# A change to a kernel

A Trainium2 kernel in raw Bass. Each change is traced through the code before it is run; then its result is given, and at the end why.

## The inputs

The reference program's inputs, by name, type and shape:

~~~text
x: float32 [16, 256, 256]
ctx_1024: float32 [16, 77, 256]
L0_xattn_sa_norm_w: float32 [256]
L0_xattn_sa_wq: float32 [256, 256]
L0_xattn_sa_wk: float32 [256, 256]
L0_xattn_sa_wv: float32 [256, 256]
L0_xattn_sa_wo: float32 [256, 256]
L0_xattn_ca_norm_w: float32 [256]
L0_xattn_ca_wq: float32 [256, 256]
L0_xattn_ca_wk: float32 [256, 256]
L0_xattn_ca_wv: float32 [256, 256]
L0_xattn_ca_wo: float32 [256, 256]
L0_xattn_mlp_norm_w: float32 [256]
L0_xattn_w_gate: float32 [256, 1024]
L0_xattn_w_up: float32 [256, 1024]
L0_xattn_w_down: float32 [1024, 256]
L1_xattn_norm1_w: float32 [256]
L1_xattn_norm1_b: float32 [256]
L1_xattn_norm2_w: float32 [256]
L1_xattn_norm2_b: float32 [256]
L1_xattn_norm3_w: float32 [256]
L1_xattn_norm3_b: float32 [256]
L1_xattn_gamma1: float32 [256]
L1_xattn_gamma2: float32 [256]
L1_xattn_fc1_w: float32 [4, 256]
L1_xattn_fc1_b: float32 [4]
L1_xattn_fc2_w: float32 [256, 4]
L1_xattn_fc2_b: float32 [256]
~~~

## The kernel

This version passes the check below. Parts that the changes do not touch are left out, as marked.

~~~python
from contextlib import ExitStack
import concourse.bass as bass
from concourse import mybir
F32 = mybir.dt.float32
F32R = mybir.dt.float32r
ALU = mybir.AluOpType
ACT = mybir.ActivationFunctionType
AX_X = mybir.AxisListType.X
P = 128
B, T, D = 16, 256, 256
SKV = 77
SKV2 = SKV + 1
NH, HD = 16, 16
INNER = 1024
FC = 4
C = D // P
QT = T // P
M = INNER // P
PAIRS = 4
RMS_EPS = 1e-6
LN_EPS = 1e-5
HEAD_SCALE = HD ** -0.5
L1_SCALE = D ** -0.5
PARTS = ((0, 0), (0, 1), (1, 0))
ATTN_W = ["sa_wq", "sa_wk", "sa_wv", "sa_wo", "ca_wq", "ca_wk", "ca_wv", "ca_wo"]
ROWS = ["n1w", "n1b", "n2w", "n2b", "n3w", "n3b", "g1", "g2"]
PREPARE = ("norm", "xn", "T", "qk", "v", "pack")
L1_KINDS = ("lnstat", "lncen", "out", "nFT", "sc", "pT", "h4", "f2", "nCT", "s2", "p2T", "pv2")
ITERATION = [
    ("norm", "mlp"), ("S", "sa", 0), ("lnstat", "nf"), ("xn", "mlp"), ("S", "sa", 1), ("lncen", "nf"), ("T", "mlp"), ("S", "sa", 2), ("nFT",),
    ("gu", 0), ("S", "sa", 3), ("maxsplit", "sa", 0), ("gu", 1), ("S", "sa", 4), ("maxT", "sa", 0), ("dnp", 0), ("S", "sa", 5), ("E", "sa", 0), ("sc",),
    ("gu", 2), ("E", "sa", 1), ("S", "sa", 6), ("dnp", 1), ("E", "sa", 2), ("pv", "sa", 0), ("S", "sa", 7), ("maxsplit", "sa", 1), ("pT",), ("gu", 3),
    ("E", "sa", 3), ("maxT", "sa", 1), ("dnp", 2), ("pv", "sa", 1), ("at", "sa", 0), ("h4",), ("gu", 4), ("E", "sa", 4), ("E", "sa", 5), ("dnp", 3),
    ("f2",), ("E", "sa", 6), ("pv", "sa", 2), ("gu", 5), ("lnstat", "nc"), ("E", "sa", 7), ("dnp", 4), ("lnstat", "nx"), ("pv", "sa", 3), ("at", "sa", 1),
    ("lncen", "nc"), ("gu", 6), ("dnp", 5), ("nCT",), ("wo", "sa"),
    ("norm", "ca"), ("cT", "ca"), ("gu", 7), ("dnp", 6), ("s2",), ("xn", "ca"), ("T", "ca"), ("dnp", 7), ("dn",), ("p2T",), ("qk", "ca"), ("v", "ca"), ("pv2",), ("out",),
    ("pack", "ca", 0), ("norm", "sa"), ("pack", "ca", 1), ("lncen", "nx"), ("xn", "sa"), ("S", "ca", 0), ("T", "sa"), ("S", "ca", 1), ("maxsplit", "ca", 0), ("qk", "sa"),
    ("S", "ca", 2), ("maxT", "ca", 0), ("S", "ca", 3), ("maxsplit", "ca", 1), ("E", "ca", 0), ("nXT",), ("maxT", "ca", 1), ("E", "ca", 1),
    ("E", "ca", 2), ("pv", "ca", 0), ("at", "ca", 0), ("E", "ca", 3), ("pv", "ca", 1), ("at", "ca", 1), ("v", "sa"), ("pack", "sa", 0), ("wo", "ca"),
    ("pack", "sa", 1),
]
LAG = 2
def track(step):
    if step[-1] in ("mlp", "nx") or step[0] in ("gu", "dnp", "dn", "nXT"):
        return -1
    if step[0] in L1_KINDS:
        return -LAG
    return 1 if step[0] in PREPARE and step[1] == "sa" else 0
def fills_of(step):
    if step[0] == "T" and step[1] == "mlp":
        return [], ["mT"]
    if step[0] in ("T", "qk", "v", "wo", "cT"):
        return [(step[1], step[0])], []
    if step[0] in ("S", "E", "maxT"):
# ... lines 55 to 61 left out
A_FILLS = [f for step in ITERATION for f in fills_of(step)[0]]
M_FILLS = [f for step in ITERATION for f in fills_of(step)[1]]
A_AHEAD = [track(step) for step in ITERATION for f in fills_of(step)[0]]
M_AHEAD = [track(step) for step in ITERATION for f in fills_of(step)[1]]
class Signal:
    def __init__(self, sem, per):
        self.sem, self.per = sem, per
    def at(self, n, j):
        return n * self.per + j
def not_first(n):
    return not isinstance(n, int) or n > 0
def build(nc, x, ctx, w, vecs, norm_w, fc1t, fc1b, fc2t, fc2b, out):
    st = ExitStack()
    with st:
        def sb(name, shape, dt=F32):
            return st.enter_context(nc.sbuf_tensor(name, shape, dt))
        def sem(name):
            return st.enter_context(nc.semaphore(name))
        def sig(name, per):
            return Signal(sem(name), per)
        wt = {n: [sb(f"{n}_{p}", [P, C, D], F32R) for p in ("hi", "lo")] for n in ATTN_W}
        for n in ("gate", "up"):
            wt[n] = [sb(f"{n}_{p}", [P, C, INNER], F32R) for p in ("hi", "lo")]
        wt["down"] = [sb(f"down_{p}", [P, M, D], F32R) for p in ("hi", "lo")]
        W_ORDER = ATTN_W + ["gate", "up", "down"]
        normw = sb("normw", [P, 3, C])
        NORM_AT = {"sa": 0, "ca": 1, "mlp": 2}
# ... lines 89 to 102 left out
        ms = {t: sb(f"{t}_meansq", [P, QT]) for t in NORM_AT}
# ... lines 104 to 106 left out
        hT_a = [sb(f"hT_a_{p}", [P, C, T], F32R) for p in ("hi", "lo")]
        hT_m = [sb(f"hT_m_{p}", [P, C, T], F32R) for p in ("hi", "lo")]
        cT = [sb(f"cT_{p}", [P, C, SKV2], F32R) for p in ("hi", "lo")]
        qT = [sb(f"qT_{p}", [P, C, T], F32R) for p in ("hi", "lo")]
        kT = [sb(f"kT_{p}", [P, C, T], F32R) for p in ("hi", "lo")]
        qpk = sb("qpk", [P, 2 * PAIRS, T], F32R)
        kpk = sb("kpk", [P, 2, 2 * PAIRS, T], F32R)
        vz = sb("vz", [P, QT, NH, 32])
        GRANULES = 2
# ... lines 116 to 119 left out
        at = xn_a
        atT = [sb(f"atT_{p}", [P, C, T], F32R) for p in ("hi", "lo")]
        hid = sb("hid", [P, 2, T])
        HID = 3
        hidT = [sb(f"hidT_{p}", [P, HID, T], F32R) for p in ("hi", "lo")]
# ... lines 125 to 130 left out
        nFT = nCT = p2T = buf[4]
        o_sb = sb("o_sb", [P, QT, D])
        row_of = lambda k: buf[k // QT][0:1, k % QT, :]
        LN = {"nf": (P, QT, 2), "nx": (SKV, 1, 0), "nc": (P, QT, 4)}
        NRM = {"nf": nF, "nx": ctx_l, "nc": nC}
# ... lines 136 to 139 left out
        nXT = sb("nXT", [P, C, SKV])
# ... lines 141 to 145 left out
        lpT = sb("lpT", [SKV, T])
# ... lines 147 to 153 left out
        ring = [st.enter_context(nc.psum_tensor(f"ring{i}", [P, 2, 512], F32)) for i in range(2)]
        down_ps = st.enter_context(nc.psum_tensor("down_ps", [P, QT, D], F32))
        od = st.enter_context(nc.psum_tensor("od", [P, 2, T], F32))
        mring = [st.enter_context(nc.psum_tensor(f"mring{i}", [P, 512], F32)) for i in range(2)]
        s_w = {n: sem(f"w_loaded_{n}") for n in W_ORDER}
        s_small = sem("small_loaded")
        N_SMALL = 5 + len(ROWS) // QT
# ... lines 161 to 171 left out
        S = {}
# ... lines 173 to 193 left out
        STAGE_COL = [512 * k for k in range(8)] + [0, 2048, 0]
        STAGE_AFTER = [0] * 8 + [4, 8, 9]
        def stage_of(k):
            cols = 512 if k < len(ATTN_W) else 2048
            return probs[:].rearrange("p g i h t -> p (g i h t)")[:, STAGE_COL[k]:STAGE_COL[k] + cols]
# ... lines 199 to 211 left out
        def ring_tile(name):
            return ring[A_FILLS.index(name) % 2]
        def mring_tile(name):
            return mring[M_FILLS.index(name) % 2]
        SPLIT = {t: (hT_m if t == "mlp" else hT_a) for t in NORM_AT}
        XN = {"sa": xn_a, "ca": xn_a, "mlp": xn_m}
        NORM_SRC = {"sa": x_sb, "ca": h1, "mlp": h2}
        def wait_norm_source(eng, tag, n):
            if tag == "sa":
                eng.wait_ge(x_in.sem, x_in.at(n, 16))
            else:
                eng.wait_ge(S[{"ca": "sa", "mlp": "ca"}[tag], "res"].sem, S[{"ca": "sa", "mlp": "ca"}[tag], "res"].at(n, 1))
        def norm_tile(tag):
            return mring_tile("mT") if tag == "mlp" else ring_tile((tag, "T"))[:, 0, :]
        def pair_head(k, tag):
            return (k // 4, k % 4, 1) if tag == "sa" else (k // 2, 2 * (k % 2), 2)
        def shifted_at(k, tag):
            tiles = QT if tag == "sa" else 1
            return k // (2 * tiles), (k // 2) % tiles, 2 * (k % 2), k // 2
        def granule(g, tag):
            return probs[:, g % GRANULES]
        def run(eng, todo):
            def one(it):
                for step in ITERATION:
                    f, n = todo.get(step[0]), it + track(step)
                    if f and (not isinstance(n, int) or 0 <= n < B):
                        f(n, *step[1:])
            for it in range(-1, LAG + 1):
                one(it)
            with eng.Fori(LAG + 1, B - 1) as it:
                one(it)
            for it in range(B - 1, B + LAG):
                one(it)
        block = st.enter_context(nc.Block())
        @block.sync
        def _(sp):
            x_v = x.rearrange("b (q p) d -> b p q d", p=P)
            o_v = out.rearrange("b (q p) d -> b p q d", p=P)
            sp.dma_start(x_sb[:], x_v[0]).then_inc(x_in.sem, 16)
            sp.dma_start(normw[:].rearrange("p n c -> p (n c)"), norm_w).then_inc(s_small, 16)
            for k in range(0, len(ROWS), QT):
                sp.dma_start(buf[k // QT][0:1, :, :], vecs[k:k + QT, :].rearrange("(o n) d -> o n d", o=1)).then_inc(s_small, 16)
            sp.dma_start(fc1t_sb[:], fc1t.rearrange("(c p) h -> p c h", p=P)).then_inc(s_small, 16)
            sp.dma_start(fc1b_sb[:], fc1b.rearrange("(h o) -> h o", o=1)).then_inc(s_small, 16)
            sp.dma_start(fc2_sb[0:FC, :], fc2t).then_inc(s_small, 16)
            sp.dma_start(fc2_sb[FC:FC + 1, :], fc2b.rearrange("(o d) -> o d", o=1)).then_inc(s_small, 16)
            for k, n in enumerate(W_ORDER):
                if STAGE_AFTER[k]:
                    sp.wait_ge(s_wlo, STAGE_AFTER[k])
                sp.dma_start(stage_of(k).rearrange("p (c n) -> p c n", n=w[n].shape[1]),
                             w[n].rearrange("(c p) n -> p c n", p=P)).then_inc(s_w[n], 16)
            sp.dma_start(ctx_sb[:], ctx[0]).then_inc(c_in.sem, 16)
            def load_x(n, *_):
                if not_first(n):
                    sp.wait_ge(S["sa", "res"].sem, S["sa", "res"].at(n - 1, 1))
                sp.dma_start(x_sb[:], x_v[n]).then_inc(x_in.sem, 16)
                if not_first(n):
                    sp.wait_ge(S["cTmm"].sem, S["cTmm"].at(n - 1, 1))
                sp.dma_start(ctx_sb[:], ctx[n]).then_inc(c_in.sem, 16)
            def load_ctx_l(n):
                if not_first(n):
                    sp.wait_ge(S["nXTmm"].sem, S["nXTmm"].at(n - 1, 1))
                sp.dma_start(ctx_l[:, 0, :], ctx[n]).then_inc(cl_in.sem, 16)
            def store(n):
                sp.wait_ge(S["o"].sem, S["o"].at(n, QT))
                sp.dma_start(o_v[n], o_sb[:]).then_inc(stored.sem, 16)
            def iteration(it):
                if not isinstance(it, int) or 0 <= it - 1 < B:
                    load_ctx_l(it - 1)
                if not isinstance(it, int) or 0 <= it < B - 1:
                    load_x(it + 1)
                if not isinstance(it, int) or 0 <= it - LAG < B:
                    store(it - LAG)
            for it in range(LAG + 1):
                iteration(it)
            with sp.Fori(LAG + 1, B - 1) as it:
                iteration(it)
            for it in range(B - 1, B + LAG):
                iteration(it)
            sp.wait_ge(stored.sem, stored.at(B - 1, 16))
        @block.gpsimd
        def _(pool):
            nc.gpsimd.memset(ident[:], 0.0).then_inc(s_cz, 1)
            nc.gpsimd.memset(sel[:].bitcast(F32), 0.0).then_inc(s_cz, 1)
            nc.gpsimd.memset(key_sel[:], 0.0).then_inc(s_cz, 1)
            pool.wait_ge(s_cz, 3)
            nc.gpsimd.affine_select(out=ident[:], in_=ident[:], compare_op=ALU.not_equal, fill=1.0, base=0,
                                    pattern=[[-1, P]], channel_multiplier=1).then_inc(s_cset, 1)
            for kind, r0, step in ((0, 1, 2), (1, 2, 0), (2, 1, 1), (3, 3, 0)):
                for i in range(PAIRS):
                    v = sel[:, kind, i, :].rearrange("p (h r d) -> p h r d", h=2, r=4)[:, :, r0:r0 + step + 1:max(step, 1), :]
                    nc.gpsimd.affine_select(out=v, in_=v.bitcast(F32), compare_op=ALU.not_equal, fill=1.0, base=-32 * i,
                                            pattern=[[-16, 2], [0, 2 if step else 1], [-1, 16]], channel_multiplier=1).then_inc(s_cset, 1)
            for part, base in enumerate((0, 8, 64 + 1, 64 + 8 + 1)):
                if part:
                    pool.wait_ge(s_cset, 1 + 4 * PAIRS + part)
                nc.gpsimd.affine_select(out=key_sel[:], in_=key_sel[:], compare_op=ALU.not_equal, fill=1.0,
                                        base=-base, pattern=[[-2, PAIRS]], channel_multiplier=1).then_inc(s_cset, 1)
            def norm(n, tag):
                pool.wait_ge(S[tag, "ms"].sem, S[tag, "ms"].at(n, 1))
                nc.gpsimd.tensor_tensor(rstd[tag][:], ms[tag][:], half_neg[:], ALU.pow).then_inc(S[tag, "rstd"].sem, 1)
            def normalised(n, tag, c):
                pool.wait_ge(S[tag, "athi"].sem, S[tag, "athi"].at(n, c + 1))
                nc.gpsimd.tensor_tensor(atT[1][:, c, :], at[:, c, :], atT[0][:, c, :].bitcast(F32), ALU.subtract).then_inc(S[tag, "atlo"].sem, 1)
            def gu(n, m):
                pool.wait_ge(S["hidhi"].sem, S["hidhi"].at(n, m + 1))
                nc.gpsimd.tensor_tensor(hidT[1][:, m % HID, :], hid[:, m % 2, :], hidT[0][:, m % HID, :].bitcast(F32), ALU.subtract).then_inc(S["hidlo"].sem, 1)
            def lnstat(n, tag):
                r, tiles, _ = LN[tag]
                pool.wait_ge(S[tag, "ve"].sem, S[tag, "ve"].at(n, 1))
                nc.gpsimd.tensor_tensor(rs[tag][:], ve[tag][:], half_neg[0:r, 0:tiles], ALU.pow).then_inc(S[tag, "rs"].sem, 1)
            def lncen(n, tag):
                r, tiles, at_row = LN[tag]
                for q in range(tiles):
                    pool.wait_ge(S[tag, "cen"].sem, S[tag, "cen"].at(n, q + 1))
                    nc.gpsimd.tensor_tensor(NRM[tag][:, q, :], NRM[tag][:, q, :], bc[0:r, at_row, :], ALU.mult).then_inc(S[tag, "scl"].sem, 1)
                for q in range(tiles):
                    pool.wait_ge(S[tag, "scl"].sem, S[tag, "scl"].at(n, q + 1))
                    nc.gpsimd.tensor_tensor(NRM[tag][:, q, :], NRM[tag][:, q, :], bc[0:r, at_row + 1, :], ALU.add).then_inc(S[tag, "nrm"].sem, 1)
            def out_(n):
                for q in range(QT):
                    pool.wait_ge(S["t1"].sem, S["t1"].at(n, q + 1))
                    nc.gpsimd.tensor_tensor(t1[:, q, :], t1[:, q, :], cross[:, q, :], ALU.add).then_inc(S["t2"].sem, 1)
                for q in range(QT):
                    pool.wait_ge(S["t2"].sem, S["t2"].at(n, q + 1))
                    nc.gpsimd.tensor_tensor(t1[:, q, :], t1[:, q, :], bc[:, 7, :], ALU.mult).then_inc(S["t3"].sem, 1)
                if not_first(n):
                    pool.wait_ge(stored.sem, stored.at(n - 1, 16))
                for q in range(QT):
                    pool.wait_ge(S["t3"].sem, S["t3"].at(n, q + 1))
                    nc.gpsimd.tensor_tensor(o_sb[:, q, :], t1[:, q, :], nF[:, q, :], ALU.add).then_inc(S["o"].sem, 1)
            pool.wait_ge(s_bc, 2)
            pool.wait_ge(s_vset, 1)
            run(pool, {"norm": norm, "at": normalised, "gu": gu, "lnstat": lnstat, "lncen": lncen, "out": out_})
        @block.scalar
        def _(act):
            for k, n in enumerate(W_ORDER):
                act.wait_ge(s_w[n], 16)
                nc.scalar.activation(wt[n][0][:].rearrange("p c n -> p (c n)"), stage_of(k), ACT.Copy).then_inc(s_whi, 1)
            act.wait_ge(s_bcmm, 1)
            for b in range(2):
                nc.scalar.activation(bc[:, 4 * b:4 * b + 4, :], ring[b][:].rearrange("p b (r d) -> p (b r) d", d=D), ACT.Copy).then_inc(s_bc, 1)
            act.wait_ge(s_small, 16 * N_SMALL)
            act.wait_ge(s_wlo, len(W_ORDER))
            def norm(n, tag):
                wait_norm_source(act, tag, n)
                for q in range(QT):
                    nc.scalar.activation(XN[tag][:, q, :], NORM_SRC[tag][:, q, :], ACT.Square,
                                         accum_out=ss[tag][:, q:q + 1]).then_inc(S[tag, "ss"].sem, 1)
            def transposed(n, tag):
                act.wait_ge(S[tag, "T"].sem, S[tag, "T"].at(n, 1))
                ps = norm_tile(tag)
                for c in range(C):
                    nc.scalar.activation(SPLIT[tag][0][:, c, :], ps[:, c * T:(c + 1) * T], ACT.Copy,
                                         scale=normw[:, NORM_AT[tag], c:c + 1]).then_inc(S[tag, "hi"].sem, 1)
            def ctx_transposed(n, tag):
                act.wait_ge(S["cTmm"].sem, S["cTmm"].at(n, 1))
                ps = ring_tile(("ca", "cT"))[:, 0, 0:C * SKV].rearrange("p (c t) -> p c t", c=C)
                nc.scalar.activation(cT[0][:, :, 0:SKV], ps, ACT.Copy).then_inc(S["cThi"].sem, 1)
            def qk(n, tag):
                act.wait_ge(S[tag, "qkmm"].sem, S[tag, "qkmm"].at(n, 1))
                ps = ring_tile((tag, "qk"))
                kw = T if tag == "sa" else SKV2
                nc.scalar.activation(qT[0][:], ps[:, 0, :].rearrange("p (c t) -> p c t", c=C), ACT.Copy).then_inc(S[tag, "qkhi"].sem, 1)
                nc.scalar.activation(kT[0][:, :, 0:kw], ps[:, 1, 0:C * kw].rearrange("p (c t) -> p c t", c=C), ACT.Copy).then_inc(S[tag, "qkhi"].sem, 1)
            def v(n, tag):
                act.wait_ge(S[tag, "vmm"].sem, S[tag, "vmm"].at(n, 1))
                rows_, tiles = (P, QT) if tag == "sa" else (SKV, 1)
                ps = ring_tile((tag, "v"))[0:rows_, 0, 0:tiles * D].rearrange("p (k s h d) -> p k s h d", k=tiles, h=2, d=HD)
                vv = vz[0:rows_, 0:tiles].rearrange("p k (s h) e -> p k s h e", h=2)
                for half in range(2):
                    nc.scalar.activation(vv[:, :, :, half, half * HD:(half + 1) * HD], ps[:, :, :, half, :], ACT.Copy).then_inc(S[tag, "vz"].sem, 1)
            def pack(n, tag, c):
                act.wait_ge(S[tag, "pqmm"].sem, S[tag, "pqmm"].at(n, c + 1))
                ps = ring_tile((tag, "pq", c))[:].rearrange("p b (s t) -> p (b s) t", t=T)
                nc.scalar.activation(qpk[:, PAIRS * c:PAIRS * (c + 1), :], ps, ACT.Copy).then_inc(S[tag, "pq"].sem, 1)
            def maxT(n, tag, c):
                act.wait_ge(S[tag, "maxT"].sem, S[tag, "maxT"].at(n, c + 1))
                for r0 in (0, 64):
                    ps = ring_tile((tag, "maxT", c))[r0:r0 + 16, 0:1, 0:T].to_broadcast([16, PAIRS, T])
                    nc.scalar.activation(qpk[r0:r0 + 16, PAIRS * c:PAIRS * (c + 1), :], ps, ACT.Copy).then_inc(S[tag, "maxrows"].sem, 1)
            def exps(n, tag, k):
                act.wait_ge(S[tag, "E"].sem, S[tag, "E"].at(n, k + 1))
                c, kt, i0, g = shifted_at(k, tag)
                if k % 2 == 0:
                    if g >= GRANULES:
                        act.wait_ge(S[tag, "pv"].sem, S[tag, "pv"].at(n, g - GRANULES + 1))
                    elif tag == "ca":
                        act.wait_ge(S["sa", "pv"].sem, S["sa", "pv"].at(n, 4 - GRANULES + g + 1))
                    else:
                        if not_first(n):
                            act.wait_ge(S["ca", "pv"].sem, S["ca", "pv"].at(n - 1, 2 - GRANULES + g + 1))
                rows_ = P if tag == "sa" else SKV
                nc.scalar.activation(granule(g, tag)[0:rows_, i0:i0 + 2, :, :].rearrange("p i h t -> p h i t"),
                                     ring_tile((tag, "E", k))[0:rows_].rearrange("p h (i t) -> p h i t", t=T),
                                     ACT.Exp, scale=HEAD_SCALE).then_inc(S[tag, "exp"].sem, 1)
            def normalised(n, tag, c):
                act.wait_ge(S[tag, "at"].sem, S[tag, "at"].at(n, c + 1))
                nc.scalar.activation(atT[0][:, c, :], at[:, c, :], ACT.Copy).then_inc(S[tag, "athi"].sem, 1)
            def gu(n, m):
                act.wait_ge(S["gu"].sem, S["gu"].at(n, m + 1))
                if m >= 2:
                    act.wait_ge(S["hidlo"].sem, S["hidlo"].at(n, m - 1))
                nc.scalar.activation(hid[:, m % 2, :], mring_tile(f"gu{m}")[:, 0:T], ACT.Tanh, scale=0.5).then_inc(S["tanh"].sem, 1)
                act.wait_ge(S["hid"].sem, S["hid"].at(n, m + 1))
                if m >= HID:
                    act.wait_ge(S["dnp"].sem, S["dnp"].at(n, m - HID + 1))
                elif not_first(n):
                    act.wait_ge(S["dnp"].sem, S["dnp"].at(n - 1, M))
                nc.scalar.activation(hidT[0][:, m % HID, :], hid[:, m % 2, :], ACT.Copy).then_inc(S["hidhi"].sem, 1)
            def evacuate(signal, done, fill, dst, rows_, cols):
                def f(n):
                    act.wait_ge(S[signal].sem, S[signal].at(n, 1))
                    nc.scalar.activation(dst, mring_tile(fill)[0:rows_, 0:cols], ACT.Copy).then_inc(S[done].sem, 1)
                return f
            def sc(n):
                act.wait_ge(S["lnm"].sem, S["lnm"].at(n, 1))
                for q in range(QT):
                    nc.scalar.activation(lp[:, q, :], mring_tile("sc")[:, q * SKV:(q + 1) * SKV], ACT.Exp,
                                         bias=lnm[:, q:q + 1], scale=L1_SCALE, accum_out=lsum[:, q:q + 1]).then_inc(S["lp"].sem, 1)
                nc.scalar.activation(xf[:], mring_tile("sc")[0:SKV, QT * SKV:QT * SKV + FC], ACT.Copy).then_inc(S["xf"].sem, 1)
            def h4(n):
                act.wait_ge(S["h4"].sem, S["h4"].at(n, 1))
                nc.scalar.activation(g5[0:FC, :], mring_tile("h4")[0:FC, 0:T], ACT.Gelu, bias=fc1b_sb[:, 0:1]).then_inc(S["g5"].sem, 1)
            def s2(n):
                act.wait_ge(S["snm"].sem, S["snm"].at(n, 1))
                for q in range(QT):
                    nc.scalar.activation(sp2[:, q, :], mring_tile("s2")[:, q * T:(q + 1) * T], ACT.Exp,
                                         bias=snm[:, q:q + 1], scale=L1_SCALE, accum_out=ssum[:, q:q + 1]).then_inc(S["sp2"].sem, 1)
            flat = lambda t: t[:].rearrange("p c t -> p (c t)")
            run(act, {"norm": norm, "T": transposed, "cT": ctx_transposed, "qk": qk, "v": v, "pack": pack, "maxT": maxT, "E": exps, "at": normalised, "gu": gu,
                      "nFT": evacuate("nFTmm", "nFT", "nFT", flat(nFT), P, C * T),
                      "nXT": evacuate("nXTmm", "nXT", "nXT", flat(nXT), P, C * SKV),
                      "sc": sc, "pT": evacuate("pTmm", "lpT", "pT", lpT[:], SKV, T), "h4": h4,
                      "f2": evacuate("f2", "cross", "f2", flat(cross), P, QT * D),
                      "nCT": evacuate("nCTmm", "nCT", "nCT", flat(nCT), P, C * T), "s2": s2,
                      "p2T": evacuate("p2Tmm", "p2T", "p2T", flat(p2T), P, QT * T)})
        @block.vector
        def _(dve):
            nc.vector.memset(half_neg[:], -0.5).then_inc(s_vset, 1)
            nc.vector.memset(vz[:], 0.0).then_inc(s_vset, 1)
            nc.vector.memset(g5[:], 1.0).then_inc(s_vset, 1)
            nc.vector.memset(kpk[:].bitcast(F32), 0.0).then_inc(s_vset, 1)
            for p in range(2):
                nc.vector.memset(cT[p][:].bitcast(F32), 0.0).then_inc(s_vset, 1)
            nc.vector.memset(ones_pad[:], 0.0).then_inc(s_vset, 1)
            nc.vector.memset(nm[:], 0.0).then_inc(s_vset, 1)
            dve.wait_ge(s_vset, 8)
            for half in range(2):
                nc.vector.memset(ones_pad[:, half, half * HD:(half + 1) * HD], 1.0).then_inc(s_vset, 1)
            for k, n in enumerate(W_ORDER):
                dve.wait_ge(s_whi, k + 1)
                hi, lo = (t[:].rearrange("p c n -> p (c n)") for t in wt[n])
                nc.vector.tensor_tensor(lo, stage_of(k), hi.bitcast(F32), ALU.subtract).then_inc(s_wlo, 1)
            def norm(n, tag):
                dve.wait_ge(S[tag, "ss"].sem, S[tag, "ss"].at(n, QT))
                nc.vector.tensor_scalar(ms[tag][:], ss[tag][:], 1.0 / D, RMS_EPS, ALU.mult, ALU.add).then_inc(S[tag, "ms"].sem, 1)
            def xn(n, tag):
                dve.wait_ge(S[tag, "rstd"].sem, S[tag, "rstd"].at(n, 1))
                wait_norm_source(dve, tag, n)
                for q in range(QT):
                    nc.vector.tensor_scalar(XN[tag][:, q, :], NORM_SRC[tag][:, q, :], rstd[tag][:, q:q + 1], None, ALU.mult).then_inc(S[tag, "xn"].sem, 1)
            def transposed(n, tag):
                dve.wait_ge(S[tag, "hi"].sem, S[tag, "hi"].at(n, C))
                ps = norm_tile(tag)
                for c in range(C):
                    nc.vector.scalar_tensor_tensor(out=SPLIT[tag][1][:, c, :], in0=ps[:, c * T:(c + 1) * T],
                                                   scalar=normw[:, NORM_AT[tag], c:c + 1], in1=SPLIT[tag][0][:, c, :].bitcast(F32),
                                                   op0=ALU.mult, op1=ALU.subtract).then_inc(S[tag, "lo"].sem, 1)
            def ctx_transposed(n, tag):
                dve.wait_ge(S["cThi"].sem, S["cThi"].at(n, 1))
                ps = ring_tile(("ca", "cT"))[:, 0, 0:C * SKV].rearrange("p (c t) -> p c t", c=C)
                nc.vector.tensor_tensor(cT[1][:, :, 0:SKV], ps, cT[0][:, :, 0:SKV].bitcast(F32), ALU.subtract).then_inc(S["cTlo"].sem, 1)
            def qk(n, tag):
                ps = ring_tile((tag, "qk"))
                kw = T if tag == "sa" else SKV2
                dve.wait_ge(S[tag, "qkhi"].sem, S[tag, "qkhi"].at(n, 1))
                nc.vector.tensor_tensor(qT[1][:], ps[:, 0, :].rearrange("p (c t) -> p c t", c=C), qT[0][:].bitcast(F32), ALU.subtract).then_inc(S[tag, "qklo"].sem, 1)
                dve.wait_ge(S[tag, "qkhi"].sem, S[tag, "qkhi"].at(n, 2))
                nc.vector.tensor_tensor(kT[1][:, :, 0:kw], ps[:, 1, 0:C * kw].rearrange("p (c t) -> p c t", c=C),
                                        kT[0][:, :, 0:kw].bitcast(F32), ALU.subtract).then_inc(S[tag, "qklo"].sem, 1)
            def pack(n, tag, c):
                if tag == "sa":
                    dve.wait_ge(S[tag, "pkmm"].sem, S[tag, "pkmm"].at(n, c + 1))
# ... lines 496 to 500 left out
                elif c == 0:
                    dve.wait_ge(S[tag, "pkmm"].sem, S[tag, "pkmm"].at(n, 1))
                    for cc in range(C):
                        for half in range(2):
                            r = slice(64 * half, 64 * half + 64)
                            ps = ring_tile((tag, "pk", 0))[r, cc, 0:PAIRS * SKV2].rearrange("p (s t) -> p s t", t=SKV2)
                            nc.vector.tensor_tensor(kpk[r, half, PAIRS * cc:PAIRS * (cc + 1), 0:SKV2], ps,
                                                    key_sel[r].rearrange("p (s o) -> p s o", o=1).to_broadcast([64, PAIRS, SKV2]), ALU.add).then_inc(S[tag, "pk"].sem, 1)
            def maxima(n, tag, k):
                dve.wait_ge(S[tag, "S"].sem, S[tag, "S"].at(n, k + 1))
                c, i, pairs = pair_head(k, tag)
                ps = ring_tile((tag, "S", k))
# ... lines 513 to 520 left out
            def maxsplit(n, tag, c):
                dve.wait_ge(S[tag, "mx"].sem, S[tag, "mx"].at(n, 4 * (c + 1)))
                for at0 in (0, 64):
                    nc.vector.tensor_scalar(nm[:, c, :, at0:at0 + 8].bitcast(F32R), mx[:, c, :, :], -1.0, None, ALU.mult).then_inc(S[tag, "nm"].sem, 1)
                for k, at0 in enumerate((0, 64)):
                    dve.wait_ge(S[tag, "nm"].sem, S[tag, "nm"].at(n, 4 * c + k + 1))
                    nc.vector.scalar_tensor_tensor(out=nm[:, c, :, at0 + 8:at0 + 16], in0=mx[:, c, :, :], scalar=-1.0, in1=nm[:, c, :, at0:at0 + 8],
                                                   op0=ALU.mult, op1=ALU.subtract).then_inc(S[tag, "nm"].sem, 1)
            def normalise(n, tag, c):
                dve.wait_ge(S[tag, "pv"].sem, S[tag, "pv"].at(n, (QT if tag == "sa" else 1) * (c + 1)))
                nc.vector.reciprocal(rD[:], od[:, 1, :]).then_inc(S[tag, "rD"].sem, 1)
                dve.wait_ge(S[tag, "rD"].sem, S[tag, "rD"].at(n, c + 1))
                nc.vector.tensor_tensor(at[:, c, :], od[:, 0, :], rD[:], ALU.mult).then_inc(S[tag, "at"].sem, 1)
            def wo(n, tag):
                dve.wait_ge(S[tag, "wo"].sem, S[tag, "wo"].at(n, 1))
                src, dst = (x_sb, h1) if tag == "sa" else (h1, h2)
                if tag == "ca" and not_first(n):
                    dve.wait_ge(S["h3"].sem, S["h3"].at(n - 1, 1))
                ps = ring_tile((tag, "wo"))[:, 0, :].rearrange("p (q d) -> p q d", q=QT)
                nc.vector.tensor_tensor(dst[:], src[:], ps, ALU.add).then_inc(S[tag, "res"].sem, 1)
            def gu(n, m):
                ps = mring_tile(f"gu{m}")
                dve.wait_ge(S["tanh"].sem, S["tanh"].at(n, m + 1))
                nc.vector.scalar_tensor_tensor(out=hid[:, m % 2, :], in0=hid[:, m % 2, :], scalar=1.0, in1=ps[:, 0:T], op0=ALU.add, op1=ALU.mult).then_inc(S["ga"].sem, 1)
                dve.wait_ge(S["ga"].sem, S["ga"].at(n, m + 1))
                nc.vector.scalar_tensor_tensor(out=hid[:, m % 2, :], in0=hid[:, m % 2, :], scalar=0.5, in1=ps[:, T:2 * T], op0=ALU.mult, op1=ALU.mult).then_inc(S["hid"].sem, 1)
            def dn(n):
                dve.wait_ge(S["dnp"].sem, S["dnp"].at(n, M))
                nc.vector.tensor_tensor(h3[:], h2[:], down_ps[:], ALU.add).then_inc(S["h3"].sem, 1)
            LN_SRC = {"nf": h3, "nx": ctx_l, "nc": cross}
            def lnstat(n, tag):
                r, tiles, _ = LN[tag]
                if tag == "nx":
                    dve.wait_ge(cl_in.sem, cl_in.at(n, 16))
                else:
                    dve.wait_ge(S[{"nf": "h3", "nc": "cross"}[tag]].sem, S[{"nf": "h3", "nc": "cross"}[tag]].at(n, 1))
                src = [LN_SRC[tag][:, q, :] for q in range(tiles)]
                for q in range(tiles):
                    nc.vector.bn_stats(stats[tag][:, q, :], src[q]).then_inc(S[tag, "st"].sem, 1)
                dve.wait_ge(S[tag, "st"].sem, S[tag, "st"].at(n, tiles))
                nc.vector.memset(ve[tag][:], LN_EPS)
                for q in range(tiles):
                    nc.vector.bn_aggr(mv[tag][:, q, :], stats[tag][:, q, :]).then_inc(S[tag, "mv"].sem, 1)
                dve.wait_ge(S[tag, "mv"].sem, S[tag, "mv"].at(n, tiles))
                nc.vector.tensor_tensor(ve[tag][:], ve[tag][:], mv[tag][:, :, 1], ALU.add).then_inc(S[tag, "ve"].sem, 1)
            def lncen(n, tag):
                src, tiles = LN_SRC[tag], LN[tag][1]
                dve.wait_ge(S[tag, "rs"].sem, S[tag, "rs"].at(n, 1))
                for q in range(tiles):
                    nc.vector.tensor_scalar(NRM[tag][:, q, :], src[:, q, :], mv[tag][:, q, 0:1], rs[tag][:, q:q + 1],
                                            ALU.subtract, ALU.mult).then_inc(S[tag, "cen"].sem, 1)
            def sc(n):
                dve.wait_ge(S["scmm"].sem, S["scmm"].at(n, 1))
                nc.vector.tensor_reduce(lmx[:], mring_tile("sc")[:, 0:QT * SKV].rearrange("p (q t) -> p q t", q=QT), AX_X, ALU.max).then_inc(S["lmx"].sem, 1)
                dve.wait_ge(S["lmx"].sem, S["lmx"].at(n, 1))
                nc.vector.tensor_scalar(lnm[:], lmx[:], -L1_SCALE, None, ALU.mult).then_inc(S["lnm"].sem, 1)
                dve.wait_ge(S["lp"].sem, S["lp"].at(n, QT))
                nc.vector.reciprocal(lrec[:], lsum[:]).then_inc(S["lrec"].sem, 1)
                dve.wait_ge(S["lrec"].sem, S["lrec"].at(n, 1))
                for q in range(QT):
                    nc.vector.tensor_scalar(lp[:, q, :], lp[:, q, :], lrec[:, q:q + 1], None, ALU.mult).then_inc(S["lpn"].sem, 1)
            def s2(n):
                dve.wait_ge(S["s2"].sem, S["s2"].at(n, 1))
                nc.vector.tensor_reduce(smx[:], mring_tile("s2")[:].rearrange("p (q t) -> p q t", q=QT), AX_X, ALU.max).then_inc(S["smx"].sem, 1)
                dve.wait_ge(S["smx"].sem, S["smx"].at(n, 1))
                nc.vector.tensor_scalar(snm[:], smx[:], -L1_SCALE, None, ALU.mult).then_inc(S["snm"].sem, 1)
                dve.wait_ge(S["sp2"].sem, S["sp2"].at(n, QT))
                nc.vector.reciprocal(srec[:], ssum[:]).then_inc(S["srec"].sem, 1)
            def pv2(n):
                dve.wait_ge(S["pv2"].sem, S["pv2"].at(n, 1))
                dve.wait_ge(S["srec"].sem, S["srec"].at(n, 1))
                for q in range(QT):
                    nc.vector.scalar_tensor_tensor(out=t1[:, q, :], in0=mring_tile("pv2")[:, q * D:(q + 1) * D], scalar=srec[:, q:q + 1],
                                                   in1=bc[:, 6, :], op0=ALU.mult, op1=ALU.mult).then_inc(S["t1"].sem, 1)
            dve.wait_ge(s_small, 16 * N_SMALL)
            dve.wait_ge(s_bc, 2)
            run(dve, {"norm": norm, "xn": xn, "T": transposed, "cT": ctx_transposed, "qk": qk, "pack": pack, "S": maxima, "maxsplit": maxsplit,
                      "at": normalise, "wo": wo, "gu": gu, "dn": dn, "lnstat": lnstat, "lncen": lncen, "sc": sc, "s2": s2, "pv2": pv2})
        @block.tensor
        def _(pe):
            mm = nc.tensor.matmul
            pe.wait_ge(s_small, 16 * N_SMALL)
            pe.wait_ge(s_vset, 10)
            for k in range(len(ROWS)):
# ... lines 605 to 609 left out
            def exists(n):
                return not isinstance(n, int) or 0 <= n < B
            def last_fill(k, ahead, n):
                it, last = n - ahead[k], k - 2
                while last >= k - len(ahead):
                    batch = it + ahead[last] - int(last < 0)
                    if exists(batch):
                        return last, batch
                    last -= 2
                return None
            def fill(n, name):
                k = A_FILLS.index(name)
                before = last_fill(k, A_AHEAD, n)
                if before:
                    signal, j = freed(A_FILLS[before[0]])
                    pe.wait_ge(signal.sem, signal.at(before[1], j))
                return ring[k % 2]
            def mfill(n, name):
                k = M_FILLS.index(name)
                before = last_fill(k, M_AHEAD, n)
                if before:
                    signal, j = freed(M_FILLS[before[0]])
                    pe.wait_ge(signal.sem, signal.at(before[1], j))
                return mring[k % 2]
            def product(outs, left, right, chunks):
                total = len(PARTS) * chunks
                for k in range(total):
                    a, b = PARTS[k // chunks]
                    last = mm(outs, left(a, k % chunks), right(b, k % chunks), start=(k == 0), stop=(k == total - 1))
                return last
            def transposed(n, tag):
                pe.wait_ge(S[tag, "xn"].sem, S[tag, "xn"].at(n, QT))
                ps = mfill(n, "mT") if tag == "mlp" else fill(n, (tag, "T"))[:, 0, :]
                for c in range(C):
                    for q in range(QT):
                        last = nc.tensor.transpose(ps[:, c * T + q * P:c * T + (q + 1) * P], XN[tag][:, q, c * P:(c + 1) * P], ident[:])
                last.then_inc(S[tag, "T"].sem, 1)
            def ctx_transposed(n, tag):
                pe.wait_ge(c_in.sem, c_in.at(n, 16))
                ps = fill(n, ("ca", "cT"))
                for c in range(C):
                    last = nc.tensor.transpose(ps[:, 0, c * SKV:(c + 1) * SKV], ctx_sb[:, c * P:(c + 1) * P], ident[0:SKV, 0:SKV])
                last.then_inc(S["cTmm"].sem, 1)
# ... lines 653 to 664 left out
            def v(n, tag):
                ps = fill(n, (tag, "v"))
                wv = wt[f"{tag}_wv"]
                for q in range(QT if tag == "sa" else 1):
                    if tag == "sa":
                        last = product(ps[:, 0, q * D:(q + 1) * D], lambda a, kc: hT_a[a][:, kc, q * P:(q + 1) * P], lambda b, kc: wv[b][:, kc, :], C)
                    else:
                        last = product(ps[0:SKV, 0, 0:D], lambda a, kc: cT[a][:, kc, 0:SKV], lambda b, kc: wv[b][:, kc, :], C)
                last.then_inc(S[tag, "vmm"].sem, 1)
# ... lines 674 to 706 left out
                last.then_inc(S[tag, "S"].sem, 1)
            def maxT(n, tag, c):
                pe.wait_ge(S[tag, "nm"].sem, S[tag, "nm"].at(n, 4 * (c + 1)))
                ps = fill(n, (tag, "maxT", c))
                for q in range(QT):
                    last = nc.tensor.transpose(ps[0:80, 0, q * P:(q + 1) * P], nm[:, c, q, :], ident[:])
                last.then_inc(S[tag, "maxT"].sem, 1)
# ... lines 714 to 722 left out
                last.then_inc(S[tag, "E"].sem, 1)
            def pv(n, tag, g):
                rows_, tiles = (P, QT) if tag == "sa" else (SKV, 1)
# ... lines 726 to 728 left out
                    pe.wait_ge(S[tag, "vz"].sem, S[tag, "vz"].at(n, 2))
                if kt == 0:
                    if c:
                        pe.wait_ge(S[tag, "at"].sem, S[tag, "at"].at(n, 1))
                    elif tag == "sa":
                        if not_first(n):
                            pe.wait_ge(S["ca", "at"].sem, S["ca", "at"].at(n - 1, 2))
                    else:
                        pe.wait_ge(S["sa", "at"].sem, S["sa", "at"].at(n, 2))
# ... lines 738 to 745 left out
                last.then_inc(S[tag, "pv"].sem, 1)
            def wo(n, tag):
                pe.wait_ge(S[tag, "athi"].sem, S[tag, "athi"].at(n, 2))
                pe.wait_ge(S[tag, "atlo"].sem, S[tag, "atlo"].at(n, 2))
                ps = fill(n, (tag, "wo"))
                for q in range(QT):
                    last = product(ps[:, 0, q * D:(q + 1) * D], lambda a, kc: atT[a][:, kc, q * P:(q + 1) * P], lambda b, kc: wt[f"{tag}_wo"][b][:, kc, :], C)
                last.then_inc(S[tag, "wo"].sem, 1)
            def gu(n, m):
                if m == 0:
                    pe.wait_ge(S["mlp", "lo"].sem, S["mlp", "lo"].at(n, C))
                ps = mfill(n, f"gu{m}")
                for k, name in enumerate(("gate", "up")):
                    last = product(ps[:, k * T:(k + 1) * T], lambda a, kc: wt[name][a][:, kc, m * P:(m + 1) * P], lambda b, kc: hT_m[b][:, kc, :], C)
                last.then_inc(S["gu"].sem, 1)
# ... lines 761 to 768 left out
                last.then_inc(S["dnp"].sem, 1)
            def transposes(n, name, signal, src, tiles, rows_, cols):
                ps = mfill(n, name)
                for c in range(cols):
                    for q in range(tiles):
                        at0 = (c * tiles + q) * rows_
                        last = nc.tensor.transpose(ps[:, at0:at0 + rows_], src[:, q, c * P:(c + 1) * P], ident[0:rows_, 0:rows_])
                last.then_inc(S[signal].sem, 1)
            def t_nF(n):
                pe.wait_ge(S["nf", "nrm"].sem, S["nf", "nrm"].at(n, QT))
                transposes(n, "nFT", "nFTmm", nF, QT, P, C)
            def t_nX(n):
                pe.wait_ge(S["nx", "nrm"].sem, S["nx", "nrm"].at(n, 1))
                transposes(n, "nXT", "nXTmm", ctx_l, 1, SKV, C)
            def sc(n):
                pe.wait_ge(S["nFT"].sem, S["nFT"].at(n, 1))
                pe.wait_ge(S["nXT"].sem, S["nXT"].at(n, 1))
                ps = mfill(n, "sc")
                for q in range(QT):
                    for c in range(C):
                        mm(ps[:, q * SKV:(q + 1) * SKV], nFT[:, c, q * P:(q + 1) * P], nXT[:, c, :], start=(c == 0), stop=(c == C - 1))
                for c in range(C):
                    last = mm(ps[0:SKV, QT * SKV:QT * SKV + FC], nXT[:, c, :], fc1t_sb[:, c, :], start=(c == 0), stop=(c == C - 1))
                last.then_inc(S["scmm"].sem, 1)
            def pT(n):
                pe.wait_ge(S["lpn"].sem, S["lpn"].at(n, QT))
                ps = mfill(n, "pT")
                for q in range(QT):
                    last = nc.tensor.transpose(ps[0:SKV, q * P:(q + 1) * P], lp[:, q, :], ident[:])
                last.then_inc(S["pTmm"].sem, 1)
            def h4(n):
                pe.wait_ge(S["lpT"].sem, S["lpT"].at(n, 1))
                pe.wait_ge(S["xf"].sem, S["xf"].at(n, 1))
                ps = mfill(n, "h4")
                mm(ps[0:FC, 0:T], xf[:], lpT[:], start=True, stop=True).then_inc(S["h4"].sem, 1)
            def f2(n):
                pe.wait_ge(S["g5"].sem, S["g5"].at(n, 1))
                ps = mfill(n, "f2")
                for q in range(QT):
                    last = mm(ps[:, q * D:(q + 1) * D], g5[:, q * P:(q + 1) * P], fc2_sb[:], start=True, stop=True)
                last.then_inc(S["f2"].sem, 1)
            def t_nC(n):
                pe.wait_ge(S["nc", "nrm"].sem, S["nc", "nrm"].at(n, QT))
                transposes(n, "nCT", "nCTmm", nC, QT, P, C)
            def s2(n):
                pe.wait_ge(S["nCT"].sem, S["nCT"].at(n, 1))
                ps = mfill(n, "s2")
                for q in range(QT):
                    for c in range(C):
                        last = mm(ps[:, q * T:(q + 1) * T], nCT[:, c, q * P:(q + 1) * P], nCT[:, c, :], start=(c == 0), stop=(c == C - 1))
                last.then_inc(S["s2"].sem, 1)
            def t_p2(n):
                pe.wait_ge(S["sp2"].sem, S["sp2"].at(n, QT))
                transposes(n, "p2T", "p2Tmm", sp2, QT, P, QT)
            def pv2(n):
                pe.wait_ge(S["p2T"].sem, S["p2T"].at(n, 1))
                ps = mfill(n, "pv2")
                for q in range(QT):
                    for kt in range(QT):
                        last = mm(ps[:, q * D:(q + 1) * D], p2T[:, kt, q * P:(q + 1) * P], nC[:, kt, :], start=(kt == 0), stop=(kt == QT - 1))
                last.then_inc(S["pv2"].sem, 1)
# ... lines 830 to 832 left out
def kernel(**inputs):
# ... lines 834 to 849 left out
    ap = {n: nc.dram_tensor(n, a.shape, mybir.dt.from_np(a.dtype), kind="ExternalInput").ap() for n, a in arrays.items()}
    out = nc.dram_tensor("out", (B, T, D), F32, kind="ExternalOutput").ap()
# ... lines 852 to 856 left out
~~~

## The check

Each version is built for the chip and then run in the instruction-level simulator with its race detector on. The run must end, and the outputs must be finite and agree with the reference within bounds. A version can fail by a data race, a semaphore race, a deadlock, NaN or inf, wrong values, a read of memory that it has not written, or a refusal by the build. The simulator fills memory that was never written with NaN and refuses most reads of bytes that still belong to an earlier tile.

## Change 1, to the kernel above

~~~diff
--- before.py
+++ after.py
@@ -24,24 +24,23 @@
 PARTS = ((0, 0), (0, 1), (1, 0))
 ATTN_W = ["sa_wq", "sa_wk", "sa_wv", "sa_wo", "ca_wq", "ca_wk", "ca_wv", "ca_wo"]
 ROWS = ["n1w", "n1b", "n2w", "n2b", "n3w", "n3b", "g1", "g2"]
-PREPARE = ("norm", "xn", "T", "qk", "v", "pack")
-L1_KINDS = ("lnstat", "lncen", "out", "nFT", "sc", "pT", "h4", "f2", "nCT", "s2", "p2T", "pv2")
+PREPARE = ("norm", "ms", "xn", "T", "qk", "v", "pack")
+L1_KINDS = ("lnstat", "lncen", "out", "nFT", "sc", "sce", "scn", "s2e", "pT", "h4", "f2", "nCT", "s2", "p2T", "pv2")
 ITERATION = [
-    ("norm", "mlp"), ("S", "sa", 0), ("lnstat", "nf"), ("xn", "mlp"), ("S", "sa", 1), ("lncen", "nf"), ("T", "mlp"), ("S", "sa", 2), ("nFT",),
-    ("gu", 0), ("S", "sa", 3), ("maxsplit", "sa", 0), ("gu", 1), ("S", "sa", 4), ("maxT", "sa", 0), ("dnp", 0), ("S", "sa", 5), ("E", "sa", 0), ("sc",),
-    ("gu", 2), ("E", "sa", 1), ("S", "sa", 6), ("dnp", 1), ("E", "sa", 2), ("pv", "sa", 0), ("S", "sa", 7), ("maxsplit", "sa", 1), ("pT",), ("gu", 3),
-    ("E", "sa", 3), ("maxT", "sa", 1), ("dnp", 2), ("pv", "sa", 1), ("at", "sa", 0), ("h4",), ("gu", 4), ("E", "sa", 4), ("E", "sa", 5), ("dnp", 3),
-    ("f2",), ("E", "sa", 6), ("pv", "sa", 2), ("gu", 5), ("lnstat", "nc"), ("E", "sa", 7), ("dnp", 4), ("lnstat", "nx"), ("pv", "sa", 3), ("at", "sa", 1),
-    ("lncen", "nc"), ("gu", 6), ("dnp", 5), ("nCT",), ("wo", "sa"),
-    ("norm", "ca"), ("cT", "ca"), ("gu", 7), ("dnp", 6), ("s2",), ("xn", "ca"), ("T", "ca"), ("dnp", 7), ("dn",), ("p2T",), ("qk", "ca"), ("v", "ca"), ("pv2",), ("out",),
-    ("pack", "ca", 0), ("norm", "sa"), ("pack", "ca", 1), ("lncen", "nx"), ("xn", "sa"), ("S", "ca", 0), ("T", "sa"), ("S", "ca", 1), ("maxsplit", "ca", 0), ("qk", "sa"),
-    ("S", "ca", 2), ("maxT", "ca", 0), ("S", "ca", 3), ("maxsplit", "ca", 1), ("E", "ca", 0), ("nXT",), ("maxT", "ca", 1), ("E", "ca", 1),
-    ("E", "ca", 2), ("pv", "ca", 0), ("at", "ca", 0), ("E", "ca", 3), ("pv", "ca", 1), ("at", "ca", 1), ("v", "sa"), ("pack", "sa", 0), ("wo", "ca"),
-    ("pack", "sa", 1),
+    ("norm", "mlp"), ("S", "sa", 0), ("S", "sa", 1), ("ms", "mlp"), ("lnstat", "nf"), ("S", "sa", 2), ("xn", "mlp"), ("T", "mlp"), ("S", "sa", 3), ("maxsplit", "sa", 0),
+    ("lncen", "nf"), ("S", "sa", 4), ("gu", 0), ("maxT", "sa", 0), ("S", "sa", 5), ("gu", 1), ("hi", 0), ("E", "sa", 0), ("S", "sa", 6), ("nFT",), ("gu", 2), ("hi", 1),
+    ("E", "sa", 1), ("dnp", 0), ("S", "sa", 7), ("maxsplit", "sa", 1), ("E", "sa", 2), ("sc",), ("pv", "sa", 0), ("dnp", 1), ("gu", 3), ("hi", 2),
+    ("E", "sa", 3), ("maxT", "sa", 1), ("sce",), ("dnp", 2), ("gu", 4), ("hi", 3), ("scn",), ("pv", "sa", 1), ("at", "sa", 0), ("E", "sa", 4), ("pT",),
+    ("dnp", 3), ("E", "sa", 5), ("gu", 5), ("hi", 4), ("lnstat", "nx"), ("E", "sa", 6), ("pv", "sa", 2), ("h4",), ("dnp", 4), ("E", "sa", 7), ("gu", 6), ("hi", 5),
+    ("f2",), ("lncen", "nx"), ("pv", "sa", 3), ("at", "sa", 1), ("dnp", 5), ("lnstat", "nc"), ("gu", 7), ("hi", 6), ("dnp", 6), ("cT", "ca"), ("hi", 7), ("lncen", "nc"), ("wo", "sa"),
+    ("norm", "ca"), ("nXT",), ("dnp", 7), ("ms", "ca"), ("xn", "ca"), ("nCT",), ("T", "ca"), ("dn",), ("s2",), ("qk", "ca"), ("s2e",), ("v", "ca"), ("norm", "sa"),
+    ("pack", "ca", 0), ("ms", "sa"), ("p2T",), ("pack", "ca", 1), ("xn", "sa"), ("S", "ca", 0), ("T", "sa"), ("S", "ca", 1), ("maxsplit", "ca", 0), ("pv2",), ("out",),
+    ("S", "ca", 2), ("maxT", "ca", 0), ("S", "ca", 3), ("maxsplit", "ca", 1), ("qk", "sa"), ("E", "ca", 0), ("maxT", "ca", 1), ("E", "ca", 1), ("v", "sa"),
+    ("E", "ca", 2), ("pv", "ca", 0), ("at", "ca", 0), ("E", "ca", 3), ("pv", "ca", 1), ("at", "ca", 1), ("pack", "sa", 0), ("pack", "sa", 1), ("wo", "ca"),
 ]
 LAG = 2
 def track(step):
-    if step[-1] in ("mlp", "nx") or step[0] in ("gu", "dnp", "dn", "nXT"):
+    if step[-1] in ("mlp", "nx") or step[0] in ("gu", "hi", "dnp", "dn", "nXT"):
         return -1
     if step[0] in L1_KINDS:
         return -LAG
@@ -307,13 +306,13 @@
                     pool.wait_ge(s_cset, 1 + 4 * PAIRS + part)
                 nc.gpsimd.affine_select(out=key_sel[:], in_=key_sel[:], compare_op=ALU.not_equal, fill=1.0,
                                         base=-base, pattern=[[-2, PAIRS]], channel_multiplier=1).then_inc(s_cset, 1)
-            def norm(n, tag):
+            def rstds(n, tag):
                 pool.wait_ge(S[tag, "ms"].sem, S[tag, "ms"].at(n, 1))
                 nc.gpsimd.tensor_tensor(rstd[tag][:], ms[tag][:], half_neg[:], ALU.pow).then_inc(S[tag, "rstd"].sem, 1)
             def normalised(n, tag, c):
                 pool.wait_ge(S[tag, "athi"].sem, S[tag, "athi"].at(n, c + 1))
                 nc.gpsimd.tensor_tensor(atT[1][:, c, :], at[:, c, :], atT[0][:, c, :].bitcast(F32), ALU.subtract).then_inc(S[tag, "atlo"].sem, 1)
-            def gu(n, m):
+            def hid_lo(n, m):
                 pool.wait_ge(S["hidhi"].sem, S["hidhi"].at(n, m + 1))
                 nc.gpsimd.tensor_tensor(hidT[1][:, m % HID, :], hid[:, m % 2, :], hidT[0][:, m % HID, :].bitcast(F32), ALU.subtract).then_inc(S["hidlo"].sem, 1)
             def lnstat(n, tag):
@@ -342,7 +341,7 @@
                     nc.gpsimd.tensor_tensor(o_sb[:, q, :], t1[:, q, :], nF[:, q, :], ALU.add).then_inc(S["o"].sem, 1)
             pool.wait_ge(s_bc, 2)
             pool.wait_ge(s_vset, 1)
-            run(pool, {"norm": norm, "at": normalised, "gu": gu, "lnstat": lnstat, "lncen": lncen, "out": out_})
+            run(pool, {"ms": rstds, "at": normalised, "hi": hid_lo, "lnstat": lnstat, "lncen": lncen, "out": out_})
         @block.scalar
         def _(act):
             for k, n in enumerate(W_ORDER):
@@ -413,6 +412,7 @@
                 if m >= 2:
                     act.wait_ge(S["hidlo"].sem, S["hidlo"].at(n, m - 1))
                 nc.scalar.activation(hid[:, m % 2, :], mring_tile(f"gu{m}")[:, 0:T], ACT.Tanh, scale=0.5).then_inc(S["tanh"].sem, 1)
+            def hid_hi(n, m):
                 act.wait_ge(S["hid"].sem, S["hid"].at(n, m + 1))
                 if m >= HID:
                     act.wait_ge(S["dnp"].sem, S["dnp"].at(n, m - HID + 1))
@@ -424,7 +424,7 @@
                     act.wait_ge(S[signal].sem, S[signal].at(n, 1))
                     nc.scalar.activation(dst, mring_tile(fill)[0:rows_, 0:cols], ACT.Copy).then_inc(S[done].sem, 1)
                 return f
-            def sc(n):
+            def sce(n):
                 act.wait_ge(S["lnm"].sem, S["lnm"].at(n, 1))
                 for q in range(QT):
                     nc.scalar.activation(lp[:, q, :], mring_tile("sc")[:, q * SKV:(q + 1) * SKV], ACT.Exp,
@@ -433,18 +433,18 @@
             def h4(n):
                 act.wait_ge(S["h4"].sem, S["h4"].at(n, 1))
                 nc.scalar.activation(g5[0:FC, :], mring_tile("h4")[0:FC, 0:T], ACT.Gelu, bias=fc1b_sb[:, 0:1]).then_inc(S["g5"].sem, 1)
-            def s2(n):
+            def s2e(n):
                 act.wait_ge(S["snm"].sem, S["snm"].at(n, 1))
                 for q in range(QT):
                     nc.scalar.activation(sp2[:, q, :], mring_tile("s2")[:, q * T:(q + 1) * T], ACT.Exp,
                                          bias=snm[:, q:q + 1], scale=L1_SCALE, accum_out=ssum[:, q:q + 1]).then_inc(S["sp2"].sem, 1)
             flat = lambda t: t[:].rearrange("p c t -> p (c t)")
-            run(act, {"norm": norm, "T": transposed, "cT": ctx_transposed, "qk": qk, "v": v, "pack": pack, "maxT": maxT, "E": exps, "at": normalised, "gu": gu,
+            run(act, {"norm": norm, "T": transposed, "cT": ctx_transposed, "qk": qk, "v": v, "pack": pack, "maxT": maxT, "E": exps, "at": normalised, "gu": gu, "hi": hid_hi,
                       "nFT": evacuate("nFTmm", "nFT", "nFT", flat(nFT), P, C * T),
                       "nXT": evacuate("nXTmm", "nXT", "nXT", flat(nXT), P, C * SKV),
-                      "sc": sc, "pT": evacuate("pTmm", "lpT", "pT", lpT[:], SKV, T), "h4": h4,
+                      "sce": sce, "pT": evacuate("pTmm", "lpT", "pT", lpT[:], SKV, T), "h4": h4,
                       "f2": evacuate("f2", "cross", "f2", flat(cross), P, QT * D),
-                      "nCT": evacuate("nCTmm", "nCT", "nCT", flat(nCT), P, C * T), "s2": s2,
+                      "nCT": evacuate("nCTmm", "nCT", "nCT", flat(nCT), P, C * T), "s2e": s2e,
                       "p2T": evacuate("p2Tmm", "p2T", "p2T", flat(p2T), P, QT * T)})
         @block.vector
         def _(dve):
@@ -463,7 +463,7 @@
                 dve.wait_ge(s_whi, k + 1)
                 hi, lo = (t[:].rearrange("p c n -> p (c n)") for t in wt[n])
                 nc.vector.tensor_tensor(lo, stage_of(k), hi.bitcast(F32), ALU.subtract).then_inc(s_wlo, 1)
-            def norm(n, tag):
+            def meansq(n, tag):
                 dve.wait_ge(S[tag, "ss"].sem, S[tag, "ss"].at(n, QT))
                 nc.vector.tensor_scalar(ms[tag][:], ss[tag][:], 1.0 / D, RMS_EPS, ALU.mult, ALU.add).then_inc(S[tag, "ms"].sem, 1)
             def xn(n, tag):
@@ -574,6 +574,7 @@
                 nc.vector.tensor_reduce(lmx[:], mring_tile("sc")[:, 0:QT * SKV].rearrange("p (q t) -> p q t", q=QT), AX_X, ALU.max).then_inc(S["lmx"].sem, 1)
                 dve.wait_ge(S["lmx"].sem, S["lmx"].at(n, 1))
                 nc.vector.tensor_scalar(lnm[:], lmx[:], -L1_SCALE, None, ALU.mult).then_inc(S["lnm"].sem, 1)
+            def scn(n):
                 dve.wait_ge(S["lp"].sem, S["lp"].at(n, QT))
                 nc.vector.reciprocal(lrec[:], lsum[:]).then_inc(S["lrec"].sem, 1)
                 dve.wait_ge(S["lrec"].sem, S["lrec"].at(n, 1))
@@ -584,6 +585,7 @@
                 nc.vector.tensor_reduce(smx[:], mring_tile("s2")[:].rearrange("p (q t) -> p q t", q=QT), AX_X, ALU.max).then_inc(S["smx"].sem, 1)
                 dve.wait_ge(S["smx"].sem, S["smx"].at(n, 1))
                 nc.vector.tensor_scalar(snm[:], smx[:], -L1_SCALE, None, ALU.mult).then_inc(S["snm"].sem, 1)
+            def s2_sum(n):
                 dve.wait_ge(S["sp2"].sem, S["sp2"].at(n, QT))
                 nc.vector.reciprocal(srec[:], ssum[:]).then_inc(S["srec"].sem, 1)
             def pv2(n):
@@ -594,8 +596,8 @@
                                                    in1=bc[:, 6, :], op0=ALU.mult, op1=ALU.mult).then_inc(S["t1"].sem, 1)
             dve.wait_ge(s_small, 16 * N_SMALL)
             dve.wait_ge(s_bc, 2)
-            run(dve, {"norm": norm, "xn": xn, "T": transposed, "cT": ctx_transposed, "qk": qk, "pack": pack, "S": maxima, "maxsplit": maxsplit,
-                      "at": normalise, "wo": wo, "gu": gu, "dn": dn, "lnstat": lnstat, "lncen": lncen, "sc": sc, "s2": s2, "pv2": pv2})
+            run(dve, {"ms": meansq, "xn": xn, "T": transposed, "cT": ctx_transposed, "qk": qk, "pack": pack, "S": maxima, "maxsplit": maxsplit,
+                      "at": normalise, "wo": wo, "gu": gu, "dn": dn, "lnstat": lnstat, "lncen": lncen, "sc": sc, "scn": scn, "s2": s2, "p2T": s2_sum, "pv2": pv2})
         @block.tensor
         def _(pe):
             mm = nc.tensor.matmul
~~~

### Trace

1. Hunks, in order.
   - Lists and `ITERATION`: `PREPARE` gains "ms", and `L1_KINDS` gains "sce", "scn" and "s2e". `ITERATION` is reordered, which shifts many fills of `ring` and `mring` and many accesses to single buffers such as `vz`, `xn_a`/`at`, `qpk`, `kpk`, `hid` and `buf[4]`. `track` gives "hi" the value -1.
   - Pool: `norm` becomes `rstds` at "ms", and `gu` becomes `hid_lo` at "hi".
   - ACT: `gu` is cut into the tanh and `hid_hi`. `sc` and `s2` move to "sce" and "s2e".
   - DVE: `norm` becomes `meansq` at "ms". `sc` is cut into `sc` and `scn`. The reciprocal of `ssum` moves to step "p2T". The dispatch tables follow.

2. Are the tracks of the new steps right? `("ms","mlp")` ends in "mlp" and gives -1, as `("norm","mlp")` does. `("ms","sa")` is in `PREPARE` and gives 1. `("ms","ca")` gives 0. "hi" gives -1 like "gu", and sce/scn/s2e give -2 like "sc" and "s2". Batches agree. Whether `fills_of` returns something for the new one-element steps lies in left-out lines, and no finding rests on it.

3. Does the gu/hi split close a cycle? The order is gu0, gu1, hi0, gu2, hi1, dnp0, dnp1, gu3, hi2, dnp2, gu4, hi3 and so on to gu7, hi6, dnp6, hi7, dnp7.
   - The tanh of m waits `S["hidlo"].at(n, m - 1)`. For m=2 that is hi0, which is earlier; for m=7 it is hi5, also earlier.
   - `hid_hi` of m=3 waits `dnp` count 1, which is dnp0 and earlier. For m=7 it waits for count 5, which is dnp4 and earlier.
   - For m<3 it waits for count 8 of batch n-1, which belongs to the preceding iteration.
   - `hid[:, m % 2, :]` is rewritten by tanh m only after hidlo m-2, so its two readers are done. The `hidlo` wait stays with the tanh. No cycle here.

4. Do the L1 splits hold? PE "sc" is followed by DVE `lnm`, then ACT `sce`, which raises lp and xf, then DVE `scn` and PE "pT". In the list, sc, sce, scn and pT stand in that order. s2, s2e and p2T do too, and pv2 waits `S["srec"]`, raised by `s2_sum` at "p2T". `buf[4]` serves nFT, nCT and p2T: nFT is read by sc before nCT is filled, and nCT is read by s2, which precedes the p2T transposes on PE. ACT writes p2T after `p2Tmm`. The Trainium skill's page on TensorE says matmuls start and complete in program order, so those reads are finished.

5. Moved `("norm","sa")`: ACT's Square writes `xn_a`, which PE reads in T ca. ACT's T ca step waits `S[tag, "T"].at(n, 1)` and stands before norm sa in ACT's stream, so the transposes are over. For norm ca, `xn_a` still holds `at` of sa, which Pool reads for atlo. ACT waits `S["sa","res"]`, which follows PE's wo, and that waits `atlo` 2. Closed. DVE's `at` of ca overwrites `xn_a` later. It waits for pv ca, which PE issues after the T sa transposes.

6. Score order: S sa 3, then maxsplit 0, maxT 0, E 0; S 7, then maxsplit 1, maxT 1, E 4. maxT 1 follows E 3 and precedes E 4. `pv` sa 2 waits `at` 1, which comes earlier. exps k=4 (g=2) waits pv count 1, and k=6 waits count 2, both earlier. pack sa 0 and 1 now follow E ca 3, so PE's reads of `qpk` and `kpk` precede `pqmm` and `pkmm`. Nothing fails here.

7. The moved `("v","sa")`. Formerly it stood after `("at","ca",1)`, hence after both pv ca steps. Now the order is E ca 0, maxT ca 1, E ca 1, `("v","sa")`, E ca 2, `("pv","ca",0)`, at ca 0, E ca 3, `("pv","ca",1)`. `vz = sb("vz", [P, QT, NH, 32])` is one buffer. v ca of batch n wrote `vz[0:77, 0:1]`, which pv ca multiplies with. v sa has track 1, so it writes batch n+1 into `vz[0:128, 0:2]`, which covers those bytes. Does anything hold ACT back until pv ca has read?

8. ACT's lines are `act.wait_ge(S[tag, "vmm"].sem, S[tag, "vmm"].at(n, 1))` and then the two activations into `vv`. The only wait is for PE's v sa products. Those stand before pv ca in PE's stream, and PE's `v` has no wait beyond `fill`. So the writes need not wait for `S["ca","pv"]`.

9. Trips by number.
   - it=-1: v sa of batch 0 runs and pv ca of batch -1 does not exist, so it is harmless.
   - it=0: v ca of batch 0 fills `vz`, then v sa of batch 1 overwrites it, while pv ca 0 and 1 of batch 0 are still to come.
   - A middle trip, it=7, does the same with batches 8 and 7.
   - it=14: batch 15 overwrites under batch 14. At it=15, v sa of batch 16 is skipped, so only the last batch escapes.

10. Could another wait order pv ca 0 against these writes? The A fills run maxT ca 1, E ca 1, v sa, E ca 2. The fill for E ca 2 takes the slot used two fills back, E ca 1's, so it waits for that fill's release and not for v sa's evacuation. pv ca 0 needs granule 0, from E ca 0 and E ca 1, and both exps stand before v sa in ACT's stream. The visible `vz` wait in `pv` is for `S[tag, "vz"].at(n, 2)`, tag ca, raised long before. So in the printed lines PE's read of `vz` in pv ca 0 and ACT's write in v sa have no order either way. Part of `pv` and `freed` is left out, so a stray extra wait cannot be excluded.

11. pv ca 1: its E ca 3 fill takes v sa's slot, so it comes after v sa's evacuation if that is what `freed` names. It would then read batch n+1's self-attention values in order, which gives finite but wrong output. This is a second consequence of the same move, met after pv ca 0.

12. Remaining places. cT ca moved before wo sa, and its target was last read by qk ca and v ca of the previous iteration, earlier on PE. lnstat nx, lncen nx and nXT keep their order, and sc of the next iteration reads nXT. On `mring`, gu4 reuses sc's tile, and sce stands before gu4 in ACT's stream, so no cycle appears. Operands keep their engines and memories, and no SBUF is added.

13. Forecast: the race on `vz` between ACT's v sa of batch n+1 and PE's pv ca 0 of batch n is met first, at it=0, and the detector should report it before values are compared. Wrong values from the same overwrite rank second, and would come first only if an unseen wait ordered the write ahead of pv ca 0.

Verdict before the run: it fails with a data race (chance of passing: 3 in 100).

### Result

The version failed with a data race.

~~~text
RaceCondition: Single-core race (core 0)
WRITE(vz) without proper synchronization with prior op READ(vz) which is PE instruction #381, but this WRITE is only synchronized with PE instructions through #376.
Prior Instruction I-3163 :  PE Matmult wait:S[sa_at]>=2 out=[dt.float32@od_set:[[512, 32], [1, 256]]] in=[dt.float32@probs_set:[[4096, 77], [1, 256]], dt.float32@vz_set:[[1024, 77], [1, 32]]] start_tensor_calc=True stop_tensor_calc=False tile_size=(128, 32) tile_position=(0, 0) 
Current Instruction I-727 : ACT Activation wait:S[sa_vmm]>=2 out=[dt.float32@vz_set:[[1024, 128], [64, 16], [1, 16]]] in=[dt.float32@ring0_set:[[1024, 128], [32, 16], [1, 16]], 0, 1, 0] func=ActivationFunctionType.Copy  update:S[sa_vz]++1
~~~

## Trying a fix

Steps 7 to 10 of the trace found this fault. WRITE(vz) is I-727, ACT in `v` for "sa", waiting only S[sa_vmm]>=2; READ(vz) is I-3163, PE instruction #381 in `pv`, with 77 rows, hence "ca". The write is ordered only after PE through #376. The step must again follow both pv ca steps; an ACT wait instead would probably deadlock through E ca 3's fill.

~~~diff
--- before.py
+++ after.py
@@ -36,6 +36,6 @@
     ("norm", "ca"), ("nXT",), ("dnp", 7), ("ms", "ca"), ("xn", "ca"), ("nCT",), ("T", "ca"), ("dn",), ("s2",), ("qk", "ca"), ("s2e",), ("v", "ca"), ("norm", "sa"),
     ("pack", "ca", 0), ("ms", "sa"), ("p2T",), ("pack", "ca", 1), ("xn", "sa"), ("S", "ca", 0), ("T", "sa"), ("S", "ca", 1), ("maxsplit", "ca", 0), ("pv2",), ("out",),
-    ("S", "ca", 2), ("maxT", "ca", 0), ("S", "ca", 3), ("maxsplit", "ca", 1), ("qk", "sa"), ("E", "ca", 0), ("maxT", "ca", 1), ("E", "ca", 1), ("v", "sa"),
-    ("E", "ca", 2), ("pv", "ca", 0), ("at", "ca", 0), ("E", "ca", 3), ("pv", "ca", 1), ("at", "ca", 1), ("pack", "sa", 0), ("pack", "sa", 1), ("wo", "ca"),
+    ("S", "ca", 2), ("maxT", "ca", 0), ("S", "ca", 3), ("maxsplit", "ca", 1), ("qk", "sa"), ("E", "ca", 0), ("maxT", "ca", 1), ("E", "ca", 1),
+    ("E", "ca", 2), ("pv", "ca", 0), ("at", "ca", 0), ("E", "ca", 3), ("pv", "ca", 1), ("at", "ca", 1), ("v", "sa"), ("pack", "sa", 0), ("pack", "sa", 1), ("wo", "ca"),
 ]
 LAG = 2
~~~

PE now issues v sa after both pv ca steps, so ACT's wait for `vmm` also orders its `vz` writes after those reads; matmuls complete in order. The number of ring fills is unchanged, and their slots and release waits are derived from the list. The fills from E ca 2 on up to v sa trade slots, without a backward wait in the printed lines. Left-out fill rules and another reordered buffer that the early stop hid remain the risk, and it is moderate. Chance of passing: 86 in 100.

The patched version passed the check.

The pass confirms that v sa behind both pv ca steps closes the race; no chip run was made. It cures the fault and gives up only v sa's earlier place. "from E ca 2 on up to v sa trade slots" is loose: E ca 2 and E ca 3 trade, while v sa moves two fills and keeps its slot. "must again follow" is too strong: a second `vz` buffer could serve. The deadlock of an ACT wait for both pv ca steps does not need "E ca 3's fill": pv ca 1 needs the exps of E ca 2 and E ca 3, which stand behind v sa in ACT's stream. The lines in which `pv` waits for those exps are left out.

## Why change 1 failed

When one engine overwrites a buffer that another engine reads, the write must be ordered after the last read of the old contents. The message reports that this order is missing. Before the change, `vmm` was raised behind both pv ca steps, and by the TensorE page of the Trainium skill matmuls complete in program order, so it covered the reads. A chip could be harmed too: the engines are synchronised only through semaphores, and pv ca can read batch 1's values.

The trace in hindsight. The forecast was right. Steps 7 to 10 decide it, and they hold.

Step 11's "E ca 3 fill takes v sa's slot" fits the failing order: the A fills run E ca 1, v sa, E ca 2, E ca 3, and two back from E ca 3 is v sa. That the read "comes after v sa's evacuation" depends on `freed`, which is left out, as the step admits.

The result settles step 10's doubt: no unseen wait orders the write behind the read. Step 11's finite wrong values were not observed, because the race was reported first; the patched version's order removes their cause as well.

To carry over. When a software-pipelined step list is reordered, check for each single buffer that the next batch's write is still ordered after the current batch's last read. Between engines, that takes a wait on the read's own completion or on a signal that implies it.
